# A change to a kernel

A Trainium2 kernel in raw Bass. Each change is traced through the code before it is run; then its result is given, and at the end why.

## The inputs

From the reference program:

~~~python
kernel_name = 'mk_dlrm_tower_d1_rec_r8_537a46'
~~~

The reference program's inputs, by name, type and shape:

~~~text
dense_ctx: float32 [2048, 16]
ids: int32 [2048, 32]
tbl_0: float32 [1250, 256]
tbl_1: float32 [1250, 256]
tbl_2: float32 [1250, 256]
tbl_3: float32 [12500, 256]
tbl_4: float32 [12500, 256]
tbl_5: float32 [1250, 256]
tbl_6: float32 [1000, 256]
tbl_7: float32 [1000, 256]
tbl_8: float32 [12500, 256]
tbl_9: float32 [12500, 256]
tbl_10: float32 [1000, 256]
tbl_11: float32 [12500, 256]
tbl_12: float32 [12500, 256]
tbl_13: float32 [1250, 256]
tbl_14: float32 [12500, 256]
tbl_15: float32 [12500, 256]
tbl_16: float32 [1250, 256]
tbl_17: float32 [1250, 256]
tbl_18: float32 [1000, 256]
tbl_19: float32 [1000, 256]
tbl_20: float32 [1250, 256]
tbl_21: float32 [1250, 256]
tbl_22: float32 [1000, 256]
tbl_23: float32 [1000, 256]
tbl_24: float32 [1250, 256]
tbl_25: float32 [1000, 256]
tbl_26: float32 [1250, 256]
tbl_27: float32 [1000, 256]
tbl_28: float32 [1000, 256]
tbl_29: float32 [1000, 256]
tbl_30: float32 [1000, 256]
tbl_31: float32 [1250, 256]
W_top1: float32 [512, 512]
b_top1: float32 [512]
W_top2: float32 [512, 256]
b_top2: float32 [256]
W_top3: float32 [256, 1]
~~~

## The kernel

This version passes the check below.

~~~python
from contextlib import ExitStack
import concourse.bass as bass
import numpy as np
from concourse import mybir
F32 = mybir.dt.float32
BF16 = mybir.dt.bfloat16
I32 = mybir.dt.int32
ALU = mybir.AluOpType
ACT = mybir.ActivationFunctionType
P = 128
SQ = 32
FG = 4
HOT = 2
HOTS = (2, 1)
HOTS_FIRST = (0, 2)
HOTS_LAST = (2, 0)
PARTS = 3
RING = 3
def slot_order(table_rows):
    by_size = sorted(range(len(table_rows)), key=lambda f: (table_rows[f], -f))
    hot = sorted(by_size[:HOT])
    return hot + [f for f in range(len(table_rows)) if f not in hot]
def pick_order(fields, n_dense):
    n = len(fields)
    half = n // 2
    def row(slot_a, slot_b):
        a, b = sorted((fields[slot_a], fields[slot_b]))
        return a * (n - 1) - a * (a - 1) // 2 + b - a - 1
    order = []
    for j in range(n - 1):
        for k in range(1, half + 1):
            order.append(row(j, j + k) if j + k < n else row(j + k - n, j + 1))
    return order + [n * (n - 1) // 2 + d for d in range(n_dense)]
def schedule(first, last):
    if first:
        order = "t0 t1 t2 d0 t3 t4 d1 t5 t6 d2 t7 d3"
    elif last:
        order = "t0 t1 t2 d0 t3 t4 d1 t5 d2 t6 t7 d3"
    else:
        order = "t0 t1 t2 t3 d0 t4 t5 d1 t6 t7 d2 d3"
    return [({"t": "turn", "d": "dots"}[x[0]], int(x[1:])) for x in order.split()]
def hots(first, last, u):
    return (HOTS_FIRST if first else HOTS_LAST if last else HOTS)[u]
def hots_of(tile, n_tiles):
    return hots(tile < 2, tile >= n_tiles - 2, tile % 2)
def lay_out_ids(ids, fields):
    n_samples, n = ids.shape
    n_tiles = n_samples // P
    out = np.zeros((P, n_tiles, n + HOT), np.int32)
    for t in range(n_tiles):
        hot = hots_of(t, n_tiles)
        of_tile = ids[t * P:(t + 1) * P][:, fields]
        out[:, t, :n - hot] = of_tile[:, hot:].reshape(n - hot, P).T
        out[:, t, n:] = of_tile[:, :HOT]
    return out
def first_rows(n_tiles, table_rows, fields):
    n = len(fields)
    begin = np.concatenate([[0], np.cumsum(table_rows)])
    out = np.zeros((P, n_tiles, n), np.int32)
    for t in range(n_tiles):
        hot = hots_of(t, n_tiles)
        out[:, t, :n - hot] = np.tile(begin[fields[hot:]], P).reshape(n - hot, P).T
    return out
def dlrm_tower(nc, dense, ids, starts, table, table_rows, fields, w1, b1, w2, b2, w3, out):
    TILES, N = starts.shape[1:]
    B = TILES * P
    D = table.shape[1]
    ND = dense.shape[1]
    F1, H1 = w1.shape
    H2 = w2.shape[1]
    STEPS = TILES // 2
    DC = D // P
    NG = N // FG
    Q = P // SQ
    HALF = N // 2
    FC = F1 // P
    C1 = H1 // P
    C2 = H2 // P
    BLOCKS = 4
    BG = SQ // BLOCKS
    USES = NG + BLOCKS
    V = table_rows[fields[0]]
    VC = -(-V // P)
    VP = V // VC
    assert USES % RING == 0 and HOT < FG and VP * VC == V
    assert all(table_rows[f] == V for f in fields[:HOT])
    assert N == SQ and DC == 2 and ND == HALF and F1 == N * HALF and TILES % 2 == 0
    with ExitStack() as ctx:
        def sb(name, shape, dt=F32):
            return ctx.enter_context(nc.sbuf_tensor(name, shape, dt))
        def psum(name, shape):
            return ctx.enter_context(nc.psum_tensor(name, shape, F32))
        def sem(name):
            return ctx.enter_context(nc.semaphore(name))
        ids_all = sb("ids_all", [P, TILES, N + HOT], I32)
        starts_sb = sb("starts_sb", [P, TILES, N], I32)
        rows_all = sb("rows_all", [P, TILES, N], I32)
        rows_now = sb("rows_now", [P, 2, N], I32)
        rows = [sb(f"rows{u}", [P, N - min(HOTS_FIRST[u], HOTS[u], HOTS_LAST[u]), D]) for u in range(2)]
        turned = sb("turned", [P, DC, P, N])
        blocks = sb("blocks", [P, SQ, N])
        squares = sb("squares", [P, N * N])
        picked = sb("picked", [P, 2, F1])
        feats = sb("feats", [P, FC, P])
        hid1 = sb("hid1", [P, C1, P])
        hid2 = sb("hid2", [P, C2, P])
        y_row = sb("y_row", [1, B])
        w1_sb = sb("w1_sb", [P, FC, H1])
        w2_sb = sb("w2_sb", [P, C1, H2])
        w3_sb = sb("w3_sb", [P, C2])
        b1_sb = sb("b1_sb", [P, C1])
        b2_sb = sb("b2_sb", [P, C2])
        ident = sb("ident", [P, P])
        hot_rest = sb("hot_rest", [VP, HOT, VC, D])
        hot_part = sb("hot_part", [VP, PARTS, HOT, VC, D], BF16)
        hot_ids = sb("hot_ids", [P, HOT])
        one_hot = sb("one_hot", [VP, 2, VC, HOT, P], BF16)
        row_int = sb("row_int", [VP, VC], I32)
        row_no = sb("row_no", [VP, VC])
        ring_ps = [psum(f"ring_ps{k}", [P, 2, FG, P]) for k in range(RING)]
        feat_ps = psum("feat_ps", [P, FC, P])
        hid1_ps = feat_ps
        hid2_ps = psum("hid2_ps", [P, FC, P])
        y_ps = hid2_ps[0:1, C2, :]
        ring_banks = [ring_ps[k][:, b, :, :] for k in range(RING) for b in range(2)]
        last_feat_ps = ring_banks[:2]
        last_hid1_ps = ring_banks[2:2 + C1]
        last_hid2_ps = last_feat_ps
        ids_ps = hid2_ps[0:VP, 0:HOT, :]
        ids_landed = [sem("first_ids_landed"), sem("ids_landed")]
        rows_known = sem("rows_known")
        rows_now_set = sem("rows_now_set")
        weights_landed = sem("weights_landed")
        ident_zero = sem("ident_zero")
        ident_ready = sem("ident_ready")
        rows_landed = [[sem(f"rows_landed{u}_{g}") for g in range(NG)] for u in range(2)]
        ring_ready = sem("ring_ready")
        ring_moved = [sem("ring_moved_dve"), sem("ring_moved_act")]
        tables_landed = [sem(f"tables_landed{h}") for h in range(HOT)]
        row_ints_made = sem("row_ints_made")
        row_nos_made = sem("row_nos_made")
        parts_made_act = sem("parts_made_act")
        parts_made_dve = sem("parts_made_dve")
        hot_ids_made = sem("hot_ids_made")
        ids_turned = sem("ids_turned")
        one_hot_made = sem("one_hot_made")
        squared = sem("squared")
        pairs_picked = [sem("pairs_picked_act"), sem("pairs_picked_dve")]
        dense_landed = [sem(f"dense_landed{u}") for u in range(2)]
        feat_ready = sem("feat_ready")
        feat_moved = sem("feat_moved")
        last_feat_moved = sem("last_feat_moved")
        hid1_ready = sem("hid1_ready")
        hid1_moved = sem("hid1_moved")
        hid2_ready = sem("hid2_ready")
        hid2_moved = sem("hid2_moved")
        y_ready = sem("y_ready")
        y_moved = sem("y_moved")
        y_stored = sem("y_stored")
        def pick(copy, u, half):
            j, end = ((0, HALF - 1), (HALF - 1, N - 1))[half]
            flat = squares[:]
            pairs = bass.AP(flat.tensor, flat.offset + (N + 1) * j + 1, [list(flat.ap[0]), [N + 1, end - j], [1, HALF]])
            return copy(picked[:, u, j * HALF:end * HALF].rearrange("p (j k) -> p j k", k=HALF), pairs)
        block = ctx.enter_context(nc.Block())
        def hots_next(last, u):
            return not last if u == 1 else hots(False, last, 1) > 0
        def gathers(w, hot):
            return range(max(w * FG - hot, 0), (w + 1) * FG - hot)
        def place_of(order, kind, n):
            return order.index((kind, n))
        def samples_done(products, hot):
            end = products * Q * (N - hot)
            return [w for w in range(NG) if w == 0 or gathers(w, hot)[0] * P < end]
        def steps(eng, body):
            body(0, True, False)
            with eng.Fori(1, STEPS - 1) as i:
                body(i, False, False)
            body(STEPS - 1, False, True)
        N_WEIGHTS = 5
        SPLIT_USES = (1, 4, 6, 7)
        MLP_USES = {"feature": 0, "layer1": 2, "layer2": 4, "layer3": 6}
        MLP_USES_LAST = {"feature": 1, "layer1": 3, "layer2": 5, "layer3": 7}
        IDS_USE = 8
        first_row = [sum(table_rows[:f]) for f in fields[:HOT]]
        @block.sync
        def _(sp):
            for tiles in (slice(0, 2), slice(2, TILES)):
                sp.dma_start(ids_all[:, tiles, :], ids[:, tiles, :]).then_inc(ids_landed[tiles.start // 2], 16)
                sp.dma_start(starts_sb[:, tiles, :], starts[:, tiles, :]).then_inc(ids_landed[tiles.start // 2], 16)
            for h in range(HOT):
                sp.wait_ge(rows_landed[0][h], 16 * FG)
                sp.dma_start(hot_rest[:, h, :, :], table[first_row[h]:first_row[h] + V, :].rearrange("(p c) d -> p c d", c=VC)).then_inc(tables_landed[h], 16)
            sp.wait_ge(rows_landed[0][4], 16 * FG)
            sp.dma_start(w1_sb[:], w1.rearrange("(c p) n -> p c n", p=P)).then_inc(weights_landed, 16)
            sp.dma_start(w2_sb[:], w2.rearrange("(c p) n -> p c n", p=P)).then_inc(weights_landed, 16)
            with nc.allow_non_contiguous_dma(reason="a bias column for each partition, a few hundred elements"):
                sp.dma_start(b1_sb[:], b1.rearrange("(c p) -> p c", p=P)).then_inc(weights_landed, 16)
                sp.dma_start(b2_sb[:], b2.rearrange("(c p) -> p c", p=P)).then_inc(weights_landed, 16)
                sp.dma_start(w3_sb[:], w3.rearrange("(c p) a -> p (c a)", p=P)).then_inc(weights_landed, 16)
            def body(i, first, last):
                for u in range(2):
                    if not first:
                        sp.wait_ge(feat_ready, i * 2 + (u - 1))
                    sp.dma_start(picked[:, u, F1 - ND:], dense[bass.ds(i * (2 * P) + u * P, P), :]).then_inc(dense_landed[u], 16)
            steps(sp, body)
            sp.wait_ge(y_moved, TILES)
            sp.dma_start(out.rearrange("b a -> a b"), y_row[:]).then_inc(y_stored, 16)
            sp.wait_ge(y_stored, 16)
        @block.gpsimd
        def _(pool):
            pool.memset(ident[:], 0.0).then_inc(ident_zero, 1)
            pool.wait_ge(ident_zero, 1)
            pool.affine_select(out=ident[:], in_=ident[:], compare_op=ALU.not_equal, fill=1.0, base=0,
                               pattern=[[-1, P]], channel_multiplier=1).then_inc(ident_ready, 1)
            pool.iota(row_int[:], [[1, VC]], base=0, channel_multiplier=VC).then_inc(row_ints_made, 1)
            def body(i, first, last):
                known = [i * 2 + (u + 1) for u in range(2)]
                turned_count = [i * (4 * USES) + (u - 2) * (2 * USES) + 2 * USES for u in range(2)]
                if not first:
                    known = [pool.snap(x) for x in known]
                    turned_count = [pool.snap(x) for x in turned_count]
                    for count in known + turned_count:
                        pool.compute_val(count)
                for u in range(2):
                    pool.wait_ge(ids_landed[0], 32)
                    pool.wait_ge(rows_now_set, known[u])
                    if not first:
                        pool.wait_ge(ring_ready, turned_count[u])
                    for kind, w in schedule(first and u == 0, last and u == 1):
                        if kind == "turn":
                            for k in gathers(w, hots(first, last, u)):
                                pool.indirect_dma_start(
                                    rows[u][:, k, :], None, table,
                                    bass.IndirectOffsetOnAxis(ap=rows_now[:, u, k:k + 1], axis=0),
                                ).then_inc(rows_landed[u][w], 16)
            steps(pool, body)
        @block.tensor
        def _(pe):
            def ring_free(i, u, first, use):
                if not (first and u == 0 and use < RING):
                    for moved in ring_moved:
                        pe.wait_ge(moved, i * (2 * USES) + (u * USES + use + 1 - RING))
            def look_up(u, hot, bank, c):
                for h in range(hot):
                    for v in range(VC):
                        for part in range(PARTS):
                            pe.matmul(bank[:, h, :], hot_part[:, part, h, v, c * P:(c + 1) * P],
                                      one_hot[:, u, v, h, :], start=(v == 0 and part == 0),
                                      stop=(v == VC - 1 and part == PARTS - 1))
            def turn(i, u, first, last, use, w):
                ring_free(i, u, first, use)
                bank = [ring_ps[use % RING][:, c, :, :] for c in range(DC)]
                hot = hots(first, last, u)
                if w == 0 and hot:
                    if first:
                        pe.wait_ge(parts_made_act, 2 * HOT)
                        pe.wait_ge(parts_made_dve, 2 * HOT)
                    pe.wait_ge(one_hot_made, i * 2 + u)
                    for c in range(DC):
                        look_up(u, hot, bank[c], c)
                n = len(gathers(w, hot))
                if first:
                    before = 0
                else:
                    n_first, n_inner = (len(gathers(w, hot[u])) for hot in (HOTS_FIRST, HOTS))
                    before = i * (16 * n_inner) + 16 * (n_first - n_inner)
                pe.wait_ge(rows_landed[u][w], before + 16 * n)
                for c in range(DC):
                    for k in gathers(w, hot):
                        turned_row = pe.transpose(bank[c][:, (k + hot) % FG, :], rows[u][:, k, c * P:(c + 1) * P], ident[:])
                    turned_row.then_inc(ring_ready, 1)
            def dot(i, u, hot, order, use, b):
                waited = 0
                for g in range(BG):
                    if g % FG == 0:
                        turned_by = max(place_of(order, "turn", w) for w in samples_done(b * BG + g + FG, hot)) + 1
                        count = max(turned_by, use + 1 - RING)
                        if count > waited:
                            for moved in ring_moved:
                                pe.wait_ge(moved, i * (2 * USES) + (u * USES + count))
                        waited = count
                    product = ring_ps[use % RING][:, g // FG, g % FG, :]
                    s = (b * BG + g) * Q
                    for c in range(DC):
                        x = turned[:, c, s:s + Q, :].rearrange("p q f -> p (q f)")
                        last = pe.matmul(product, x, x, start=(c == 0), stop=(c == DC - 1))
                    if g % FG == FG - 1:
                        last.then_inc(ring_ready, 1)
            def turn_ids(n, first_tile):
                pe.wait_ge(hot_ids_made, n)
                if not first_tile:
                    pe.wait_ge(y_moved, n - 1)
                for h in range(HOT):
                    last = pe.transpose(ids_ps[:, h, :], hot_ids[:, h:h + 1].to_broadcast([P, VP]), ident[:])
                last.then_inc(ids_turned, 1)
            def feature(n, v, landed, first_tile):
                for half in pairs_picked:
                    pe.wait_ge(half, n + 1)
                pe.wait_ge(dense_landed[v], landed)
                if not first_tile:
                    pe.wait_ge(hid1_moved, n * C1)
                for c in range(FC):
                    last = pe.transpose(feat_ps[:, c, :], picked[:, v, c * P:(c + 1) * P], ident[:])
                last.then_inc(feat_ready, 1)
            def layer1(n, first_tile):
                if first_tile:
                    pe.wait_ge(weights_landed, 16 * N_WEIGHTS)
                pe.wait_ge(feat_moved, n + 1)
                for m in range(C1):
                    for c in range(FC):
                        last = pe.matmul(hid1_ps[:, m, :], w1_sb[:, c, m * P:(m + 1) * P], feats[:, c, :],
                                         start=(c == 0), stop=(c == FC - 1))
                last.then_inc(hid1_ready, 1)
            def layer2(n, ids_next=True):
                pe.wait_ge(hid1_moved, n * C1 + C1)
                if ids_next:
                    pe.wait_ge(one_hot_made, n + 1)
                else:
                    pe.wait_ge(y_moved, n)
                for m in range(C2):
                    for c in range(C1):
                        last = pe.matmul(hid2_ps[:, m, :], w2_sb[:, c, m * P:(m + 1) * P], hid1[:, c, :],
                                         start=(c == 0), stop=(c == C1 - 1))
                last.then_inc(hid2_ready, 1)
            def layer3(n):
                pe.wait_ge(hid2_moved, n * C2 + C2)
                for c in range(C2):
                    last = pe.matmul(y_ps, w3_sb[:, c:c + 1], hid2[:, c, :], start=(c == 0), stop=(c == C2 - 1))
                last.then_inc(y_ready, 1)
            def last_mlp(n):
                half = FC // 2
                pe.wait_ge(pairs_picked[0], n + 1)
                for c in range(FC):
                    if c == 1:
                        pe.wait_ge(pairs_picked[1], n + 1)
                        pe.wait_ge(dense_landed[1], STEPS * 16)
                    turned_feats = pe.transpose(last_feat_ps[c // half][:, c % half, :], picked[:, 1, c * P:(c + 1) * P], ident[:])
                    if c % half == half - 1:
                        turned_feats.then_inc(feat_ready, 1)
                for part in range(2):
                    pe.wait_ge((feat_moved, last_feat_moved)[part], (n + 1, 1)[part])
                    for m in range(C1):
                        for c in range(part * half, (part + 1) * half):
                            hid = pe.matmul(last_hid1_ps[m][:, 0, :], w1_sb[:, c, m * P:(m + 1) * P], feats[:, c, :],
                                            start=(c == 0), stop=(c == FC - 1))
                        if part:
                            hid.then_inc(hid1_ready, 1)
                for c in range(C1):
                    pe.wait_ge(hid1_moved, n * C1 + c + 1)
                    for m in range(C2):
                        hid = pe.matmul(last_hid2_ps[m][:, 0, :], w2_sb[:, c, m * P:(m + 1) * P], hid1[:, c, :],
                                        start=(c == 0), stop=(c == C1 - 1))
                        if c == C1 - 1:
                            hid.then_inc(hid2_ready, 1)
                pe.wait_ge(y_moved, n)
                layer3(n)
            pe.wait_ge(ident_ready, 1)
            def body(i, first, last):
                for u in range(2):
                    after = MLP_USES_LAST if last and u == 1 else MLP_USES
                    before = i * 2 + (u - 1)
                    mlp = not (first and u == 0)
                    first_mlp = first and u == 1
                    order = schedule(first and u == 0, last and u == 1)
                    for use, (kind, k) in enumerate(order):
                        if kind == "turn":
                            turn(i, u, first, last, use, k)
                        else:
                            dot(i, u, hots(first, last, u), order, use, k)
                        if mlp and use == after["feature"]:
                            feature(before, 1 - u, i * 16 + u * 16, first_mlp)
                        if mlp and use == after["layer1"]:
                            layer1(before, first_mlp)
                        if mlp and use == after["layer2"]:
                            layer2(before, ids_next=hots(first, last, u) > 0)
                        if mlp and use == after["layer3"]:
                            layer3(before)
                        if use == IDS_USE and hots_next(last, u):
                            turn_ids(before + 2, first and u == 0)
            steps(pe, body)
            last_mlp(TILES - 1)
        def move_turned(eng, copy, c, i, u, hot, use, w):
            eng.wait_ge(ring_ready, i * (4 * USES) + (u * 2 * USES + 2 * use + 1 + c))
            bank = ring_ps[use % RING][:, c, :, :].rearrange("p f s -> p (f s)")
            cold = N - hot
            if w == 0 and hot:
                copy(turned[:, c, :, 0:hot], bank[:, 0:hot * P].rearrange("p (f s) -> p s f", s=P))
            at, end = gathers(w, hot)[0] * P, (gathers(w, hot)[-1] + 1) * P
            shift = (w * FG - hot) * P
            while at < end:
                s, f = divmod(at, cold)
                whole = (end - at) // cold if f == 0 else 0
                if whole:
                    to = at + whole * cold
                    last = copy(turned[:, c, s:s + whole, hot:N],
                                bank[:, at - shift:to - shift].rearrange("p (s f) -> p s f", f=cold))
                else:
                    to = min(end, at + cold - f)
                    last = copy(turned[:, c, s, hot + f:hot + f + to - at], bank[:, at - shift:to - shift])
                at = to
            last.then_inc(ring_moved[c], 1)
        def move_dots(eng, copy, moved, quarters, i, u, use, b):
            eng.wait_ge(ring_ready, i * (4 * USES) + (u * 2 * USES + 2 * use + 2))
            for q in quarters:
                part = slice(q * SQ, (q + 1) * SQ)
                last = copy(blocks[part, b * BG:(b + 1) * BG, :],
                            ring_ps[use % RING][part, :, :, q * N:(q + 1) * N].rearrange("p a g f -> p (a g) f"))
            last.then_inc(moved, 1)
        @block.vector
        def _(dve):
            def move_y(n):
                dve.wait_ge(y_ready, n + 1)
                dve.tensor_copy(y_row[:, bass.ds(n * P, P)].rearrange("a (g q) -> a q g", q=Q),
                                y_ps.rearrange("a (q g) -> a q g", q=Q)).then_inc(y_moved, 1)
            def find_ids(n):
                if not isinstance(n, int) or n > 1:
                    dve.wait_ge(ids_turned, n - 1)
                dve.tensor_copy(hot_ids[:],
                                ids_all[:, bass.ds(n, 1), N:].rearrange("p a f -> p (a f)")).then_inc(hot_ids_made, 1)
            def set_rows(n, slot):
                dve.tensor_copy(rows_now[:, slot, :], rows_all[:, bass.ds(n, 1), :].rearrange("p a f -> p (a f)")).then_inc(rows_now_set, 1)
            def make_one_hot(n, slot):
                dve.wait_ge(ids_turned, n)
                for v in range(VC):
                    last = dve.tensor_scalar(one_hot[:, slot, v, :, :], ids_ps[:], row_no[:, v:v + 1], None, ALU.is_equal)
                last.then_inc(one_hot_made, 1)
            def split(k):
                part, h = divmod(k, HOT)
                dve.wait_ge(parts_made_act, k + 1)
                dve.tensor_tensor((hot_rest[:, h], hot_part[:, 2, h])[part], hot_rest[:, h], hot_part[:, part, h],
                                  ALU.subtract).then_inc(parts_made_dve, 1)
            for tiles in (slice(0, 2), slice(2, TILES)):
                dve.wait_ge(ids_landed[tiles.start // 2], 32)
                dve.tensor_tensor(rows_all[:, tiles, :], ids_all[:, tiles, 0:N], starts_sb[:, tiles, :],
                                  ALU.add).then_inc(rows_known, 1)
                if tiles.start == 0:
                    dve.wait_ge(rows_known, 1)
                    for slot in range(2):
                        set_rows(slot, slot)
            dve.wait_ge(rows_known, 2)
            dve.wait_ge(row_ints_made, 1)
            dve.tensor_copy(row_no[:], row_int[:]).then_inc(row_nos_made, 1)
            dve.wait_ge(row_nos_made, 1)
            def body(i, first, last):
                for u in range(2):
                    n = i * 2 + u
                    after = MLP_USES_LAST if last and u == 1 else MLP_USES
                    if hots_next(last, u):
                        find_ids(n + 1)
                    for use, (kind, k) in enumerate(schedule(first and u == 0, last and u == 1)):
                        if kind == "turn":
                            move_turned(dve, dve.tensor_copy, 0, i, u, hots(first, last, u), use, k)
                            if k == NG - 1 and not last:
                                set_rows(n + 2, u)
                        else:
                            move_dots(dve, dve.tensor_copy, ring_moved[0], range(0, Q // 2), i, u, use, k)
                        if first and u == 0 and use in SPLIT_USES:
                            split(SPLIT_USES.index(use))
                        if use == after["layer3"] and not (first and u == 0):
                            move_y(i * 2 + (u - 1))
                        if use == IDS_USE and hots_next(last, u):
                            make_one_hot(n + 1, 1 - u)
                    for moved in ring_moved:
                        dve.wait_ge(moved, i * (2 * USES) + (u + 1) * USES)
                    if not (first and u == 0):
                        dve.wait_ge(pairs_picked[0], i * 2 + u)
                    for rows_j in (slice(0, HALF), slice(HALF, N)):
                        dve.transpose(squares[:, rows_j.start * N:rows_j.stop * N].rearrange("p (j i) -> p j i", i=N),
                                      blocks[:, :, rows_j].rearrange("p s j -> p j s")).then_inc(squared, 1)
                    dve.wait_ge(squared, i * 4 + (2 * u + 2))
                    if not first:
                        dve.wait_ge(feat_ready, i * 2 + (u - 1))
                    pick(dve.tensor_copy, u, 1).then_inc(pairs_picked[1], 1)
            steps(dve, body)
            dve.wait_ge(feat_ready, TILES + 1)
            dve.tensor_copy(feats[:, FC // 2:, :], last_feat_ps[1][:, 0:FC // 2, :]).then_inc(last_feat_moved, 1)
            dve.wait_ge(hid2_ready, TILES + 1)
            dve.tensor_scalar(hid2[:, 1, :], last_hid2_ps[1][:, 0, :], b2_sb[:, 1:2], 0.0, ALU.add, ALU.max).then_inc(hid2_moved, 1)
            move_y(TILES - 1)
        @block.scalar
        def _(act):
            def move_feature(n):
                act.wait_ge(feat_ready, n + 1)
                act.copy(feats[:], feat_ps[:]).then_inc(feat_moved, 1)
            def relu1(n):
                act.wait_ge(hid1_ready, n + 1)
                for m in range(C1):
                    act.activation(hid1[:, m, :], hid1_ps[:, m, :], ACT.Relu, bias=b1_sb[:, m:m + 1]).then_inc(hid1_moved, 1)
            def relu2(n):
                act.wait_ge(hid2_ready, n + 1)
                for m in range(C2):
                    act.activation(hid2[:, m, :], hid2_ps[:, m, :], ACT.Relu, bias=b2_sb[:, m:m + 1]).then_inc(hid2_moved, 1)
            def split(k):
                part, h = divmod(k, HOT)
                if part == 0:
                    act.wait_ge(tables_landed[h], 16)
                else:
                    act.wait_ge(parts_made_dve, h + 1)
                act.copy(hot_part[:, part, h], hot_rest[:, h]).then_inc(parts_made_act, 1)
            def body(i, first, last):
                for u in range(2):
                    after = MLP_USES_LAST if last and u == 1 else MLP_USES
                    before = i * 2 + (u - 1)
                    mlp = not (first and u == 0)
                    for use, (kind, k) in enumerate(schedule(first and u == 0, last and u == 1)):
                        if kind == "turn":
                            move_turned(act, act.copy, 1, i, u, hots(first, last, u), use, k)
                        else:
                            if k == 0 and mlp:
                                act.wait_ge(squared, i * 4 + 2 * u)
                            move_dots(act, act.copy, ring_moved[1], range(Q // 2, Q), i, u, use, k)
                        if first and u == 0 and use in SPLIT_USES:
                            split(SPLIT_USES.index(use))
                        if mlp and use == after["feature"]:
                            move_feature(before)
                        if mlp and use == after["layer1"]:
                            relu1(before)
                        if mlp and use == after["layer2"]:
                            relu2(before)
                    act.wait_ge(squared, i * 4 + (2 * u + 1))
                    if not first:
                        act.wait_ge(feat_ready, i * 2 + (u - 1))
                    pick(act.copy, u, 0).then_inc(pairs_picked[0], 1)
            steps(act, body)
            act.wait_ge(feat_ready, TILES)
            act.copy(feats[:, 0:FC // 2, :], last_feat_ps[0][:, 0:FC // 2, :]).then_inc(feat_moved, 1)
            for m in range(C1):
                act.wait_ge(hid1_ready, TILES + m)
                act.activation(hid1[:, m, :], last_hid1_ps[m][:, 0, :], ACT.Relu, bias=b1_sb[:, m:m + 1]).then_inc(hid1_moved, 1)
            act.wait_ge(hid2_ready, TILES)
            act.activation(hid2[:, 0, :], last_hid2_ps[0][:, 0, :], ACT.Relu, bias=b2_sb[:, 0:1]).then_inc(hid2_moved, 1)
def kernel(**inputs):
    import numpy as _np
    import concourse.bacc as _bacc
    from concourse import mybir as _mybir
    from concourse.bass_utils import run_bass_kernel_spmd as _run
    nc = _bacc.Bacc("TRN2", target_bir_lowering=False, num_devices=1)
    n_tables = sum(name.startswith("tbl_") for name in inputs)
    laid = {name: _np.ascontiguousarray(a) for name, a in inputs.items()}
    tables = [laid.pop(f"tbl_{f}") for f in range(n_tables)]
    table_rows = [a.shape[0] for a in tables]
    fields = slot_order(table_rows)
    laid["table"] = _np.concatenate(tables, axis=0)
    laid["ids"] = _np.ascontiguousarray(lay_out_ids(laid["ids"], fields))
    laid["starts"] = _np.ascontiguousarray(first_rows(laid["ids"].shape[1], table_rows, fields))
    n_samples, n_dense = laid["dense_ctx"].shape
    laid["dense_ctx"] = _np.ascontiguousarray(
        laid["dense_ctx"].reshape(n_samples // P, SQ, P // SQ, n_dense).transpose(0, 2, 1, 3).reshape(n_samples, n_dense))
    laid["W_top1"] = _np.ascontiguousarray(laid["W_top1"][pick_order(fields, n_dense)])
    arrays = {f"in_{name}": a for name, a in laid.items()}
    arg = {
        name: nc.dram_tensor(f"in_{name}", a.shape, _mybir.dt.from_np(a.dtype), kind="ExternalInput").ap()
        for name, a in laid.items()
    }
    out = nc.dram_tensor("out_0", (n_samples, 1), _mybir.dt.float32, kind="ExternalOutput").ap()
    dlrm_tower(nc, arg["dense_ctx"], arg["ids"], arg["starts"], arg["table"], table_rows, fields,
               arg["W_top1"], arg["b_top1"], arg["W_top2"], arg["b_top2"], arg["W_top3"], out)
    r = _run(nc, [arrays], core_ids=[0])
    return r.results[0]["out_0"]
~~~

## The check

Each version is built for the chip and then run in the instruction-level simulator with its race detector on. The run must end, and the outputs must be finite and agree with the reference within bounds. A version can fail by a data race, a semaphore race, a deadlock, NaN or inf, wrong values, a read of memory that it has not written, or a refusal by the build. The simulator fills memory that was never written with NaN and refuses most reads of bytes that still belong to an earlier tile.

## Change 1, to the kernel above

~~~diff
--- before.py
+++ after.py
@@ -167,6 +167,8 @@
             return not last if u == 1 else hots(False, last, 1) > 0
         def gathers(w, hot):
             return range(max(w * FG - hot, 0), (w + 1) * FG - hot)
+        def products(use, half):
+            return ring_ps[use % RING][:, half, 0, :].rearrange("p (g f) -> p g f", f=N)
         def place_of(order, kind, n):
             return order.index((kind, n))
         def samples_done(products, hot):
@@ -280,11 +282,11 @@
                             for moved in ring_moved:
                                 pe.wait_ge(moved, i * (2 * USES) + (u * USES + count))
                         waited = count
-                    product = ring_ps[use % RING][:, g // FG, g % FG, :]
                     s = (b * BG + g) * Q
                     for c in range(DC):
-                        x = turned[:, c, s:s + Q, :].rearrange("p q f -> p (q f)")
-                        last = pe.matmul(product, x, x, start=(c == 0), stop=(c == DC - 1))
+                        for q in range(Q):
+                            x = turned[:, c, s + q, :]
+                            last = pe.matmul(products(use, g // FG)[q * SQ:(q + 1) * SQ, g % FG, :], x, x, start=(c == 0), stop=(c == DC - 1))
                     if g % FG == FG - 1:
                         last.then_inc(ring_ready, 1)
             def turn_ids(n, first_tile):
@@ -400,13 +402,10 @@
                     last = copy(turned[:, c, s, hot + f:hot + f + to - at], bank[:, at - shift:to - shift])
                 at = to
             last.then_inc(ring_moved[c], 1)
-        def move_dots(eng, copy, moved, quarters, i, u, use, b):
-            eng.wait_ge(ring_ready, i * (4 * USES) + (u * 2 * USES + 2 * use + 2))
-            for q in quarters:
-                part = slice(q * SQ, (q + 1) * SQ)
-                last = copy(blocks[part, b * BG:(b + 1) * BG, :],
-                            ring_ps[use % RING][part, :, :, q * N:(q + 1) * N].rearrange("p a g f -> p (a g) f"))
-            last.then_inc(moved, 1)
+        def move_dots(eng, copy, half, i, u, use, b):
+            eng.wait_ge(ring_ready, i * (4 * USES) + (u * 2 * USES + 2 * use + (half + 1)))
+            copy(blocks[:, b * BG + half * FG:b * BG + (half + 1) * FG, :],
+                 products(use, half)).then_inc(ring_moved[half], 1)
         @block.vector
         def _(dve):
             def move_y(n):
@@ -454,7 +453,7 @@
                             if k == NG - 1 and not last:
                                 set_rows(n + 2, u)
                         else:
-                            move_dots(dve, dve.tensor_copy, ring_moved[0], range(0, Q // 2), i, u, use, k)
+                            move_dots(dve, dve.tensor_copy, 0, i, u, use, k)
                         if first and u == 0 and use in SPLIT_USES:
                             split(SPLIT_USES.index(use))
                         if use == after["layer3"] and not (first and u == 0):
@@ -509,7 +508,7 @@
                         else:
                             if k == 0 and mlp:
                                 act.wait_ge(squared, i * 4 + 2 * u)
-                            move_dots(act, act.copy, ring_moved[1], range(Q // 2, Q), i, u, use, k)
+                            move_dots(act, act.copy, 1, i, u, use, k)
                         if first and u == 0 and use in SPLIT_USES:
                             split(SPLIT_USES.index(use))
                         if mlp and use == after["feature"]:
~~~

### Trace

1. The diff, hunk by hunk.
- Helper: adds `products(use, half)`, a view of `ring_ps[use % RING][:, half, 0, :]` as [128, 4, 32].
- `dot`: removes the 128x128 `product`. Each (g, c) now issues four matmuls, one per q, from `turned[:, c, s + q, :]` into partitions 32q to 32q+31, columns 32(g%4) to 32(g%4)+31 of bank `g // FG`.
- `move_dots`: each engine moves one bank (half) over all 128 partitions, waits for `2 * use + (half + 1)` on `ring_ready`, and increments `ring_moved[half]`.
- Vector call: half 0 in place of quarters 0 and 1.
- Scalar call: half 1 in place of quarters 2 and 3.

2. Names and shapes. N = SQ = 32 by the assert, Q = 4, FG = 4, BG = 8. `ring_ps[k][:, half, 0, :]` holds 128 fp32 per partition, so "(g f)" with f=32 gives g=4. The parameter `products` inside `samples_done` shadows the helper only there, and that body never calls it. In `dot` no local is called `products`, so the closure resolves. `s + q` reaches at most 31*4+3 = 127, inside the 128 samples of `turned`.

3. Is each matmul legal? Both operands are [128, 32] fp32 in SBUF starting at partition 0, and the output is [32, 32] in PSUM. Output starts are 0, 32, 64 and 96, which are the four column tile starts that the Trainium skill's page on TensorE allows, with the row tile taken from operand start 0. The output is 32 fp32 = 128 bytes per partition at byte 0, 128, 256 or 384 of one 2 KiB bank. The call gives no tile position, and the lines that derive it from the operands are not printed.

4. Do the banks fall where the code assumes? `ring_ps[k]` is 2*4*128*4 = 4096 bytes per partition, two banks. Three of them use six; `feat_ps`, with FC = 512/128 = 4, takes one and `hid2_ps` one, eight in total. The index `half` therefore selects a whole bank, with no sharing between halves.

5. Do the interleaved groups clear one another? For g=0 the order is c=0: q0, q1, q2, q3 with start, then c=1: q0 to q3 without it. The start for q1 falls between q0's two matmuls, in the same bank. The Trainium skill's PSUM page limits the clearing to the bank times the written quadrants, and each M=32 output at 32q is exactly quadrant q. So q1's start leaves q0's bits alone, and at c=1 each quadrant adds.

For g=1, start clears the bits of the columns g=0 used too, but the data stays and g=0 has had both of its c contributions. Later matmuls in this bank write only columns 32 to 127. At g=4 the bank changes to half 1. The sums of g=0 survive, including through g=3.

6. Can concurrent column tiles collide in one bank? All four use all 128 rows, so they share one row tile and differ in column tile and partitions. Different column tiles may write one bank at disjoint partitions; the collision concerns different row tiles or another engine. No row tile differs here.

7. Is the completion signal enough? `last` at g=3 is c=1, q=3, and it carries the only increment for sixteen groups. Matmuls complete in program order, tiled ones included, so q=0 to q=2 and the earlier g have finished by then. At g=7 the second increment follows.

8. Counts. USES = 8+4 = 12. First tile, d0 at use 3: earlier uses contribute 6. Bank 0 is ready at 7, and DVE waits for 2*3+1 = 7; bank 1 is ready at 8, and ACT waits for 8. Middle, i=1, u=0, d0 at use 4: 48+8+1 = 57 for DVE and 58 for ACT, against 48+8 increments before the use. Last tile, u=1, d3 at use 11: the offset within the step is 24+22+1 = 47 and 48, the full 48 for two tiles. A turn still adds two, one per c, so each formula lands on its own bank's increment.

9. DVE now starts while PE writes g=4 to 7. It reads the bank of half 0 and PE writes the bank of half 1. ACT reads half 1 only after the second increment, while DVE may still read half 0. No two engines meet in one bank.

10. Reuse of the ring. Use 6 takes the tensor of use 3. PE waits for both `ring_moved` at u*12 + use + 1 - 3, so 4 for use 6: DVE has freed half 0 and ACT half 1. In `dot`, `count` is at least `use + 1 - RING` at g=0, before the first write. Each engine still adds exactly one per use, to its own semaphore, so no wait elsewhere shifts.

11. Contents. Formerly `blocks[32q+i, b*8+a*4+g, f]` came from column 32q+f of product g in bank a, i.e. the dot of rows i and f of sample (b*8+a*4+g)*4+q. Now `turned[:, c, s + q, :]` forms that same dot at partition 32q+i, column 32g+f. The target slice b*8+half*4 to +4 matches [128, 4, 32]. For b=3, half=1 it is 28 to 32, the end of `blocks`. All 128 columns read are written by g%4 = 0 to 3, so nothing unset is read.

12. Did the wider partition range of each engine break an ordering on `blocks`? DVE's transposes read all partitions after waiting on both `ring_moved` at (u+1)*12, so both halves have landed. ACT's first write of the next tile follows `act.wait_ge(squared, i * 4 + 2 * u)`, which covers both transposes of the previous tile (i=1, u=0: 4, after tiles 0 and 1 at two each). DVE's next write follows its own wait for `2*u+2`. Inside one tile the engines write disjoint columns.

13. Did anything rely on DVE's stronger old wait? The next writes to `turned` wait for a later turn's increment, which PE issues after all the matmuls of an earlier dot. Samples moved by t7 while d2 is current are disjoint from those d2 reads, and `samples_done` still gates d3. `pairs_picked` follows both full `ring_moved` counts, so `last_mlp` reuses ring banks only after both engines have emptied them.

14. Deadlock: DVE waits for an earlier value than before, ACT for the same one, and PE's waits are unchanged. No cycle is added.

15. Weighing. Values, counts, banks and reuse all close. The riskiest new access is the group of column-tiled matmuls with interleaved starts in one bank, closed by `[q * SQ:(q + 1) * SQ, g % FG, :]`, which keeps each group in its own quadrant. What remains is how the builder treats fp32 output tiles starting at 32, 64 and 96. The forecast is a pass.

Verdict before the run: it passes the check (chance of passing: 86 in 100).

### Result

The version passed the check. It also gave the right result on a Trainium2 chip.

## Why change 1 passed

A near version failed with a data race:

~~~text
PsumBankConflict: PSUM bank conflict (core 0): DVE READ(ring_ps0) and the earlier PE WRITE(ring_ps0) both use PSUM bank 0, partitions 0-31, and nothing orders them: the earlier instruction is PE instruction #69 and engine DVE is only synchronized with PE instructions through #56.
Prior Instruction I-776 :  PE Matmult out=[dt.float32@ring_ps0_set+160:[[1024, 32], [1, 32]]] in=[dt.float32@turned_set+4736:[[8192, 128], [1, 32]], dt.float32@turned_set+4736:[[8192, 128], [1, 32]]] start_tensor_calc=False stop_tensor_calc=True tile_size=(128, 32) tile_position=(0, 0) 
[cut]
~~~

From that version to this one:

~~~diff
--- before.py
+++ after.py
@@ -168,6 +168,6 @@
         def gathers(w, hot):
             return range(max(w * FG - hot, 0), (w + 1) * FG - hot)
-        def products(use):
-            return ring_ps[use % RING][:, 0, :, :].rearrange("p f s -> p (f s)")[:, 0:BG * N].rearrange("p (g f) -> p g f", f=N)
+        def products(use, half):
+            return ring_ps[use % RING][:, half, 0, :].rearrange("p (g f) -> p g f", f=N)
         def place_of(order, kind, n):
             return order.index((kind, n))
@@ -287,5 +287,5 @@
                         for q in range(Q):
                             x = turned[:, c, s + q, :]
-                            last = pe.matmul(products(use)[q * SQ:(q + 1) * SQ, g, :], x, x, start=(c == 0), stop=(c == DC - 1))
+                            last = pe.matmul(products(use, g // FG)[q * SQ:(q + 1) * SQ, g % FG, :], x, x, start=(c == 0), stop=(c == DC - 1))
                     if g % FG == FG - 1:
                         last.then_inc(ring_ready, 1)
@@ -406,5 +406,5 @@
             eng.wait_ge(ring_ready, i * (4 * USES) + (u * 2 * USES + 2 * use + (half + 1)))
             copy(blocks[:, b * BG + half * FG:b * BG + (half + 1) * FG, :],
-                 products(use)[:, half * FG:(half + 1) * FG, :]).then_inc(ring_moved[half], 1)
+                 products(use, half)).then_inc(ring_moved[half], 1)
         @block.vector
         def _(dve):
~~~

The riskiest place is the earlier hand-off. DVE now waits for `2 * use + (half + 1)` with half 0, so it starts copying while PE still runs g = 4 to 7 of the same dot.

The deciding rule, in the Trainium skill's PSUM page and enforced by the message, is that PE and another engine must not touch one bank and 32-partition quadrant at once, whatever the columns. Here `ring_ps[use % RING][:, half, 0, :]` and `products(use, g // FG)` put g 0–3 in one 2 KiB bank and g 4–7 in the other. Each `ring_ready` increment thus finishes a whole bank.

The near version kept the same waits but packed all eight g into `ring_ps[use % RING][:, 0, :, :]`, 8*32*4 = 1024 bytes of one bank. Its message names a PE write at `ring_ps0_set+160`. 160/32 = 5, so it is g = 5; `turned_set+4736` is 4096 + 20*32, so c = 1, sample 20, q = 0. DVE, synchronized only through #56, read bank 0, partitions 0-31, while #69 wrote it. Disjoint columns did not help.

The interleaved starts are safe for another reason: each q writes exactly one quadrant, and a start clears bits only in the quadrants written.

The trace in hindsight. The forecast was right. Step 9 decided it, with step 4 on the banks and step 8 on the counts. Recounting gives the same figures: 7 and 8 for the first d0, 57 and 58 at i=1, 47 and 48 for the last d3, 4 for the reuse at use 6, and sample 127 as the maximum. Steps 3 and 15 left open how output tiles at partitions 32, 64 and 96 are treated; the accepted build and the right chip result settle that. Steps 5 and 6, on interleaved starts and column tiles in one bank, rested on the PSUM page and also agree with the chip result.

To carry over. When a change lets one engine read part of a PSUM result while TensorE still writes the rest, check that each semaphore increment completes a whole bank (or separate quadrants), since disjoint columns of one bank and quadrant still collide.
